# Double-buffering the per-chunk state rows in the edge pass, with per-chunk loads of the window bases and a bf16 penalty table to make room

A Trainium2 kernel in raw Bass, reviewed for correctness before it was run.

## The reference

~~~python
import numpy as np
import jax
import jax.numpy as jnp
def _softmax(x, axis=-1):
    return jax.nn.softmax(x, axis=axis)
def _gelu(x):
    return jax.nn.gelu(x, approximate=True)
def _silu(x):
    return jax.nn.silu(x)
def _sigmoid(x):
    return jax.nn.sigmoid(x)
def _layernorm(x, axis=-1, eps=1e-05):
    m = jnp.mean(x, axis=axis, keepdims=True)
    v = jnp.var(x, axis=axis, keepdims=True)
    return (x - m) / jnp.sqrt(v + eps)
def _scatter_add(tgt, idx, src, axis=0):
    return tgt.at[idx].add(src)
def _segment_sum(src, seg, n):
    return jax.ops.segment_sum(src, seg, n)
kernel_name = 'mk_gnn_preln_d1_gnn_r8_719f78'
def setup_inputs(seed: int=0):
    np.random.seed(seed)
    _w = jnp.asarray
    def _rec_inputs():
        import jax
        import jax.numpy as jnp
        _gk = jax.random.key(seed)
        x = -0.000202 + 1 * jax.random.normal(jax.random.fold_in(_gk, 1), (12500, 128), jnp.float32)
        _s = jax.random.randint(jax.random.fold_in(_gk, 2), (100000,), 0, 12500, jnp.int32)
        _d = jax.random.randint(jax.random.fold_in(_gk, 3), (100000,), 0, 12500, jnp.int32)
        _loop = jnp.arange(12500, dtype=jnp.int32)
        src = jnp.concatenate([_s, _d, _loop])
        dst = jnp.concatenate([_d, _s, _loop])
        _o = jnp.argsort(dst, stable=True)
        src = src[_o]
        dst = dst[_o]
        edge_attr_128 = -8.513e-05 + 0.999844 * jax.random.normal(jax.random.fold_in(_gk, 12), (212500, 128), jnp.float32)
        edge_weight1 = jax.random.uniform(jax.random.fold_in(_gk, 13), (212500, 1), jnp.float32, 0.0, 0.999998)
        return (x, src, dst, edge_attr_128, edge_weight1)
    x, src, dst, edge_attr_128, edge_weight1 = _rec_inputs()
    def _L0_gnn_setup():
        import jax, jax.numpy as jnp
        import numpy as np
        import math
        NUM_HEADS = 8
        HEAD_DIM = 16
        SCALE = 1.0 / math.sqrt(HEAD_DIM)
        def _segment_softmax(logits, seg, num):
            m = jax.ops.segment_max(logits, seg, num_segments=num)
            m = jax.lax.stop_gradient(jnp.where(jnp.isfinite(m), m, 0.0))
            e = jnp.exp(logits - m[seg])
            den = jax.ops.segment_sum(e, seg, num_segments=num)
            den = jnp.where(den == 0, 1.0, den)
            return e / den[seg]
        key = jax.random.key(seed)
        ks = jax.random.split(key, 9)
        N, E, F = (6250, 80000, 128)
        node_h = jax.random.normal(ks[0], (N, F), jnp.float32)
        edge_h = jax.random.normal(ks[1], (E, F), jnp.float32)
        distance = jax.random.uniform(ks[2], (E, 1), jnp.float32, minval=0.1, maxval=1.0)
        src = jax.random.randint(ks[3], (E,), 0, N, jnp.int32)
        dst = jax.random.randint(ks[4], (E,), 0, N, jnp.int32)
        def lin(k):
            kw, kb = jax.random.split(k)
            W = jax.random.normal(kw, (F, F), jnp.float32) / math.sqrt(F)
            b = jax.random.normal(kb, (F,), jnp.float32) * 0.02
            return (W, b)
        Wq, bq = lin(ks[5])
        Wk, bk = lin(ks[6])
        Wv, bv = lin(ks[7])
        Wo, bo = lin(ks[8])
        lam = jnp.array(1.0, jnp.float32)
        return dict(node_h=node_h, edge_h=edge_h, distance=distance, Wq=Wq, bq=bq, Wk=Wk, bk=bk, Wv=Wv, bv=bv, Wo=Wo, bo=bo, lam=lam, src=src, dst=dst)
    _L0_gnn_all = _L0_gnn_setup()
    _L0_gnn_in = {k: v for k, v in _L0_gnn_all.items() if k in ('Wq', 'bq', 'Wk', 'bk', 'Wv', 'bv', 'Wo', 'bo', 'lam')}
    del _L0_gnn_all
    return {'x': x, 'src': src, 'dst': dst, 'edge_attr_128': edge_attr_128, 'edge_weight1': edge_weight1, 'L0_gnn_Wq': _L0_gnn_in['Wq'], 'L0_gnn_bq': _L0_gnn_in['bq'], 'L0_gnn_Wk': _L0_gnn_in['Wk'], 'L0_gnn_bk': _L0_gnn_in['bk'], 'L0_gnn_Wv': _L0_gnn_in['Wv'], 'L0_gnn_bv': _L0_gnn_in['bv'], 'L0_gnn_Wo': _L0_gnn_in['Wo'], 'L0_gnn_bo': _L0_gnn_in['bo'], 'L0_gnn_lam': _L0_gnn_in['lam']}
def reference(x, src, dst, edge_attr_128, edge_weight1, L0_gnn_Wq, L0_gnn_bq, L0_gnn_Wk, L0_gnn_bk, L0_gnn_Wv, L0_gnn_bv, L0_gnn_Wo, L0_gnn_bo, L0_gnn_lam):
    import jax
    import jax.numpy as jnp
    def _L0_gnn_ref(node_h, edge_h, distance, Wq, bq, Wk, bk, Wv, bv, Wo, bo, lam, src, dst):
        import jax, jax.numpy as jnp
        import numpy as np
        import math
        NUM_HEADS = 8
        HEAD_DIM = 16
        SCALE = 1.0 / math.sqrt(HEAD_DIM)
        def _segment_softmax(logits, seg, num):
            m = jax.ops.segment_max(logits, seg, num_segments=num)
            m = jax.lax.stop_gradient(jnp.where(jnp.isfinite(m), m, 0.0))
            e = jnp.exp(logits - m[seg])
            den = jax.ops.segment_sum(e, seg, num_segments=num)
            den = jnp.where(den == 0, 1.0, den)
            return e / den[seg]
        N = node_h.shape[0]
        q = (node_h @ Wq.T + bq).reshape(N, NUM_HEADS, HEAD_DIM)
        k = (edge_h @ Wk.T + bk).reshape(-1, NUM_HEADS, HEAD_DIM)
        v = (node_h @ Wv.T + bv).reshape(N, NUM_HEADS, HEAD_DIM)
        qs, qd = (q[src], q[dst])
        in_m = jnp.sum(qs * k, axis=-1)
        out_m = jnp.sum(qd * k, axis=-1)
        diag_m = jnp.sum(qs * qd, axis=-1)
        att = jnp.power(distance, lam)
        score = (_segment_softmax(in_m * SCALE, dst, N) + _segment_softmax(out_m * SCALE, dst, N) + _segment_softmax(diag_m * SCALE, dst, N)) * att
        h = jax.ops.segment_sum(score[..., None] * v[dst], dst, num_segments=N)
        h = h.reshape(N, NUM_HEADS * HEAD_DIM)
        out = h @ Wo.T + bo
        return jax.nn.leaky_relu(out, negative_slope=0.1)
    h = jnp.maximum(_layernorm(x, axis=-1), 0.0)
    x = x + _L0_gnn_ref(h, edge_attr_128, edge_weight1, L0_gnn_Wq, L0_gnn_bq, L0_gnn_Wk, L0_gnn_bk, L0_gnn_Wv, L0_gnn_bv, L0_gnn_Wo, L0_gnn_bo, L0_gnn_lam, src, dst)
    return x
_drawn_inputs = setup_inputs
def setup_inputs(seed=0):
    import zlib
    import numpy as np
    out = dict(_drawn_inputs(seed))
    spreads = {}
    factors = {'L0_gnn_bq': 40.855, 'L0_gnn_bk': 64.0, 'L0_gnn_bv': 3.508, 'L0_gnn_bo': 5.336}
    for name, (base, spread) in spreads.items():
        noise = np.random.default_rng([zlib.crc32(name.encode()), seed]).standard_normal(out[name].shape)
        drawn = base * np.exp(spread * noise) if base else spread * noise
        out[name] = jnp.asarray(drawn.astype(out[name].dtype))
    for name, factor in factors.items():
        out[name] = (out[name] * factor).astype(out[name].dtype)
    return out
~~~

## The kernel before

This version passed the check below.

Parts that the change does not touch are left out, as marked.

~~~python
from contextlib import ExitStack
import concourse.bass as bass
from concourse import mybir
ALU = mybir.AluOpType
ACT = mybir.ActivationFunctionType
AX_X = mybir.AxisListType.X
F32 = mybir.dt.float32
I32 = mybir.dt.int32
BF16 = mybir.dt.bfloat16
P = 128
N, E, F = 12500, 212500, 128
H, D = 8, 16
SCALE = 1.0 / D ** 0.5
EPS = 1e-5
SLOPE = 0.1
NT = -(-N // P)
NPAD = P * NT
HALF = NT // 14
NSTEP = NT // HALF
NCH = -(-E // (P * P))
T = NCH * P
EPAD = P * T
SUP = 16
NSUP = P // SUP
GRP = 4
NG = SUP // GRP
CH = 3 * H
CPS = CH // NSUP
W1 = P + 1
ROW = 3 * CH
BIG = 1e30
NN = NT + 1
NCOL = NCH * NSUP
LB = 11
NB = NN // LB
TINY = 2.0 ** -63
assert NCOL >= NN and NB * LB == NN and NB % 2
def need(eng, sem, n):
    if not isinstance(n, int) or n > 0:
        eng.wait_ge(sem, n)
def gnn_kernel(nc, x, idx, dst_rows, dst_prev, dst_first, ea, dist, wqvT, bqv, wkT, bk, woT, bo, lam, ident_in,
               iota_in, square_in, out):
    q_tab = nc.dram_tensor("q_tab", (NPAD + P, F), F32, kind="Internal").ap()
    near_tab = nc.dram_tensor("near_tab", (3, EPAD), BF16, kind="Internal").ap()
    v_tab = nc.dram_tensor("v_tab", (NPAD, F), F32, kind="Internal").ap()
    state = nc.dram_tensor("state", (EPAD, ROW), F32, kind="Internal").ap()
# ... lines 47 to 51 left out
    with ExitStack() as ctx:
        def sb(name, shape, dt=F32):
            return ctx.enter_context(nc.sbuf_tensor(name, shape, dt))
        def sem(name):
            return ctx.enter_context(nc.semaphore(name))
        ident = sb("ident", [P, P])
        wk_sb = sb("wk_sb", [P, F])
        bk3_sb = sb("bk3_sb", [3, GRP * F], BF16)
        ones3_sb = sb("ones3_sb", [3, P], BF16)
        square_sb = sb("square_sb", [5, P], BF16)
        bases = sb("bases", [1, T], I32)
        first_f = sb("first_f", [P, T])
        nid = sb("nid", [P, NCOL + 1])
        nidh = sb("nidh", [P, NCOL])
        pen = sb("pen", [P, T])
        att = sb("att", [P, T])
        last_i = sb("last_i", [P, NT + 1], I32)
        has = sb("has", [P, NT])
        fix_i = sb("fix_i", [P, 1], I32)
        whole_pen = sb("whole_pen", [P, 1])
        cont_pen = sb("cont_pen", [P, 1])
        node_pass(nc, locals())
        rows = sb("rows", [P, P, ROW])
        edge_pass(nc, locals(), rows)
        finish_runs(nc, locals(), rows)
        out_pass(nc, locals())
def node_pass(nc, env):
    ident, wk_sb, bk3_sb, ones3_sb, square_sb, bases, first_f, nid, nidh = (env[k] for k in (
        "ident", "wk_sb", "bk3_sb", "ones3_sb", "square_sb", "bases", "first_f", "nid", "nidh"))
    pen, att, fix_i, whole_pen, cont_pen = (env[k] for k in ("pen", "att", "fix_i", "whole_pen", "cont_pen"))
    x_v, q_v, v_v, q_tab, dst_rows, dst_prev, dst_first, near_tab = (env[k] for k in (
        "x_v", "q_v", "v_v", "q_tab", "dst_rows", "dst_prev", "dst_first", "near_tab"))
    NLOAD = 9
    with ExitStack() as ctx:
        def sb(name, shape, dt=F32):
            return ctx.enter_context(nc.sbuf_tensor(name, shape, dt))
        def psum(name, shape):
            return ctx.enter_context(nc.psum_tensor(name, shape, F32))
        def sem(name):
            return ctx.enter_context(nc.semaphore(name))
# ... lines 92 to 102 left out
        qv_ps = psum("qv_ps", [P, 8, 2 * F])
        dst_i = sb("dst_i", [P, 2, T], I32)
        dst_f = sb("dst_f", [P, T])
        prev_f = sb("prev_f", [P, T])
        same = sb("same", [P, T])
        first_i = sb("first_i", [P, T], I32)
        dist_sb = sb("dist_sb", [P, T])
        lnd = sb("lnd", [P, T])
# ... lines 111 to 144 left out
        dst_in = sem("dst_in")
        first_in = sem("first_in")
        step = sem("step")
        ln_ready = sem("ln_ready")
# ... lines 149 to 151 left out
        bk_out = sem("bk_out")
        near_ready = sem("near_ready")
        near_out = sem("near_out")
        zeros_ready = sem("zeros_ready")
        block = ctx.enter_context(nc.Block())
        @block.sync
        def _(sp):
            sp.dma_start(dst_i[:, 0, :], dst_rows.rearrange("(p c) i -> p (c i)", p=P)).then_inc(dst_in, 16)
            sp.dma_start(dst_i[:, 1, :], dst_prev).then_inc(dst_in, 16)
            sp.dma_start(first_i[:, :], dst_first.to_broadcast([P, T])).then_inc(first_in, 16)
            sp.dma_start(bases[:, :], dst_first).then_inc(first_in, 16)
            sp.dma_start(ident[:, :], env["ident_in"]).then_inc(consts, 16)
            sp.dma_start(nid[:, :], env["iota_in"]).then_inc(consts, 16)
            sp.dma_start(wqv_sb[:, :], env["wqvT"]).then_inc(consts, 16)
            sp.dma_start(bqv_sb[:, :], env["bqv"].to_broadcast([P, 2 * F])).then_inc(consts, 16)
            sp.dma_start(wk_sb[:, :], env["wkT"]).then_inc(consts, 16)
            sp.dma_start(bk_f[:, :], env["bk"]).then_inc(consts, 16)
            sp.dma_start(square_sb[:, :], env["square_in"]).then_inc(consts, 16)
            sp.dma_start(lam_sb[:, :], env["lam"].to_broadcast([P, 1])).then_inc(consts, 16)
            sp.dma_start(dist_sb[:, :], env["dist"]).then_inc(consts, 16)
            def step_pair(w):
                for b in range(2):
                    k = 2 * w + b
                    need(sp, h_ready, k - 1)
                    sp.dma_start(xs[:, b, :, :], x_v[:, bass.ds(k * HALF * F, HALF * F)]).then_inc(x_in[b], 16)
            def store_pair(w):
                for b in range(2):
                    k = 2 * w + b
                    sp.wait_ge(qv_copied, k + 1)
                    sp.dma_start(q_v[:, bass.ds(k * HALF * F, HALF * F)], qs[:, b, :, :]).then_inc(q_out[b], 16)
                    sp.dma_start(v_v[:, bass.ds(k * HALF * F, HALF * F)], vs[:, b, :, :]).then_inc(q_out[b], 16)
            step_pair(0)
            with sp.Fori(1, NSTEP // 2) as w:
                step_pair(w)
                store_pair(w - 1)
            store_pair(NSTEP // 2 - 1)
            sp.wait_ge(bk_ready, 1)
            for j in range(3):
                for g in range(GRP):
                    sp.dma_start(bk3_sb[j:j + 1, g * F:(g + 1) * F], bk_parts[:, j, :]).then_inc(bk_out, 16)
            sp.wait_ge(zeros_ready, 1)
            sp.dma_start(q_tab[NPAD:NPAD + P, :], zeros[:, :]).then_inc(bk_out, 16)
# ... lines 194 to 197 left out
            sp.wait_ge(near_out, 48)
            sp.wait_ge(bk_out, 16 * (3 * GRP + 1))
            for b in range(2):
                sp.wait_ge(q_out[b], 32 * (NSTEP // 2))
# ... lines 202 to 242 left out
        def _(dve):
            nc.vector.memset(eps_sb[:, :], EPS).then_inc(made, 1)
            nc.vector.memset(ones3_sb[:, :], 1.0).then_inc(made, 1)
            nc.vector.memset(zeros[:, :], 0.0).then_inc(zeros_ready, 1)
            def normalise(k, b):
# ... lines 248 to 262 left out
            def take_qv(k, w, b):
                dve.wait_ge(qv_ready, k + 1)
                need(dve, q_out[b], 32 * w)
                for o, c0 in ((qs, 0), (vs, F)):
                    c = nc.vector.tensor_tensor(o[:, b, :, :], qv_ps[:, 0:HALF, c0:c0 + F],
                                                bqv_sb[:, None, c0:c0 + F].to_broadcast([P, HALF, F]), ALU.add)
                c.then_inc(qv_copied, 1)
            def pair(w):
                for b in range(2):
                    k = 2 * w + b
                    node_stats(k, w, b)
                    normalise(k, b)
                    take_qv(k, w, b)
            dve.wait_ge(first_in, 32)
            nc.vector.tensor_copy(first_f[:, :], first_i[:, :]).then_inc(step, 1)
            dve.wait_ge(consts, 16 * NLOAD)
            nc.vector.tensor_scalar(nidh[:, :], nid[:, 0:NCOL], 0.5, None, ALU.add).then_inc(step, 1)
            dve.wait_ge(dst_in, 32)
            nc.vector.tensor_copy(dst_f[:, :], dst_i[:, 0, :]).then_inc(step, 1)
            nc.vector.tensor_copy(prev_f[:, :], dst_i[:, 1, :]).then_inc(step, 1)
            dve.wait_ge(step, 4)
            nc.vector.tensor_scalar(clipped[:, :], dist_sb[:, :], TINY, None, ALU.max).then_inc(clipped_ready, 1)
            nc.vector.tensor_scalar(lam0[:, :], lam_sb[:, :], 0.0, None, ALU.is_le).then_inc(step, 1)
            nc.vector.tensor_tensor(same[:, :], dst_f[:, :], prev_f[:, :], ALU.is_equal).then_inc(step, 1)
            dve.wait_ge(step, 6)
            nc.vector.tensor_scalar(pen[:, :], same[:, :], -1.0, BIG, ALU.add, ALU.mult).then_inc(step, 1)
            nc.vector.tensor_copy(nfirst[:, 1:2], dst_f[:, 0:1]).then_inc(step, 1)
            dve.wait_ge(step, 8)
            nc.vector.tensor_tensor(prev_f[:, :], dst_f[:, :], nfirst[:, 1:2].to_broadcast([P, T]), ALU.is_equal
                                    ).then_inc(step, 1)
            dve.wait_ge(step, 9)
            nc.vector.tensor_reduce(nfirst[:, 0:1], prev_f[:, :], AX_X, ALU.add).then_inc(step, 1)
            nc.vector.tensor_copy(cont_pen[:, :], pen[:, 0:1]).then_inc(step, 1)
            dve.wait_ge(step, 11)
            nc.vector.tensor_scalar(nfirst[:, 2:3], nfirst[:, 0:1], float(T), -1.0, ALU.is_equal, ALU.add
                                    ).then_inc(step, 1)
            dve.wait_ge(step, 12)
            nc.vector.scalar_tensor_tensor(out=whole_pen[:, :], in0=nfirst[:, 2:3], scalar=BIG, in1=cont_pen[:, :],
                                           op0=ALU.mult, op1=ALU.add).then_inc(step, 1)
            nc.vector.tensor_tensor(nfirst[:, 3:4], nfirst[:, 0:1], nid[:, NCOL:NCOL + 1], ALU.add).then_inc(step, 1)
            dve.wait_ge(step, 14)
            nc.vector.tensor_copy(fix_i[:, :], nfirst[:, 3:4]).then_inc(step, 1)
# ... lines 305 to 317 left out
            nc.vector.tensor_tensor(rel[:, :].rearrange("p (c i) -> p c i", i=P),
                                    dst_f[:, :].rearrange("p (c i) -> p c i", i=P),
                                    dst_f[:, ::P].unsqueeze(2).to_broadcast([P, NCH, P]), ALU.subtract
                                    ).then_inc(step, 1)
            dve.wait_ge(step, 20)
# ... lines 323 to 329 left out
            dve.wait_ge(step, 24)
            nc.vector.tensor_copy(near[:, 0, :], high_i[:, :]).then_inc(near_ready, 1)
            nc.vector.tensor_copy(near[:, 1, :], low_i[:, :]).then_inc(near_ready, 1)
            nc.vector.tensor_scalar(keep[:, :], dist_sb[:, :], TINY, lam0[:, 0:1], ALU.is_ge, ALU.max
                                    ).then_inc(step, 1)
            dve.wait_ge(step, 25)
            dve.wait_ge(power_ready, 1)
            nc.vector.tensor_tensor(att[:, :], power[:, :], keep[:, :], ALU.mult).then_inc(step, 1)
def edge_pass(nc, env, rows):
    ident, wk_sb, bk3_sb, ones3_sb, square_sb, bases, first_f, nid, nidh = (env[k] for k in (
        "ident", "wk_sb", "bk3_sb", "ones3_sb", "square_sb", "bases", "first_f", "nid", "nidh"))
    pen, att, last_i, has = (env[k] for k in ("pen", "att", "last_i", "has"))
    q_tab, idx, ea, state_v, near_tab, dst_rows = (env[k] for k in (
        "q_tab", "idx", "ea", "state_v", "near_tab", "dst_rows"))
    near_v = near_tab.rearrange("j (p t) -> j p t", p=P)
    with ExitStack() as ctx:
        def sb(name, shape, dt=F32):
            return ctx.enter_context(nc.sbuf_tensor(name, shape, dt))
        def psum(name, shape):
            return ctx.enter_context(nc.psum_tensor(name, shape, F32))
        def sem(name):
            return ctx.enter_context(nc.semaphore(name))
        ea_sb = sb("ea_sb", [P, 2, SUP * P])
        idx_sb = sb("idx_sb", [P, 2, SUP], I32)
        near_sb = sb("near_sb", [5, 2, SUP * P], BF16)
        window = sb("window", [P, NG, GRP, F])
        onehot = sb("onehot", [P, 2, GRP * P])
        qpair = sb("qpair", [P, NG, 2, GRP * F])
        prod = sb("prod", [P, 2, 3, GRP * F])
        logits = sb("logits", [P, 2, CH, P])
        staged = sb("staged", [P, CPS, P])
        pen3 = sb("pen3", [P, CPS, W1])
        terms = sb("terms", [P, 4, CPS, W1])
        sums = sb("sums", [P, 3, CPS, W1])
        diffs = sb("diffs", [P, 2, CPS, P])
        shifted = sb("shifted", [P, CPS, P])
        sign_out = sb("sign_out", [P, T], BF16)
        signs = sb("signs", [P, NCOL])
        tile_f = sb("tile_f", [P, NN])
        tile_i = sb("tile_i", [P, NN], I32)
        tile_b = sb("tile_b", [P, 2, LB], I32)
        cnt = sb("cnt", [P, NN])
        last_f = sb("last_f", [P, NN])
        rows_i = ea_sb[:, :, 0:LB * P].bitcast(I32)
        k_ps = psum("k_ps", [P, 2, GRP * F])
        qd_ps = psum("qd_ps", [P, 2, GRP * F])
        sq_ps = psum("sq_ps", [P, 2, GRP * P])
        t_ps = psum("t_ps", [P, 4, P])
        ea_in = [sem("ea_in0"), sem("ea_in1")]
        idx_in = [sem("idx_in0"), sem("idx_in1")]
        near_in = [sem("near_in0"), sem("near_in1")]
        q_in = [sem(f"q_in{g}") for g in range(NG)]
        window_in = [sem(f"window_in{g}") for g in range(NG)]
        squares_ready = sem("squares_ready")
        onehot_ready = sem("onehot_ready")
        k_ready = sem("k_ready")
        qd_ready = sem("qd_ready")
        qd_copied = sem("qd_copied")
        prods_ready = sem("prods_ready")
# ... lines 389 to 397 left out
        sums_ready = sem("sums_ready")
        rows_ready = sem("rows_ready")
        rows_out = sem("rows_out")
        ones_ready = sem("ones_ready")
        pool_turns = sem("pool_turns1")
        signs_ready = sem("signs_ready")
        step = sem("tile_step")
        batch_ready = sem("batch_ready")
        rows_in = [sem("rows_in0"), sem("rows_in1")]
        rows_used = sem("rows_used")
        le_ready = sem("le_ready")
        print("SBUF left", nc.sbuf_bytes_remaining() if callable(nc.sbuf_bytes_remaining) else nc.sbuf_bytes_remaining)
        block = ctx.enter_context(nc.Block())
        def over_chunks(eng, pair):
            for c in range(2):
                pair(c, 0)
                with eng.Fori(1, NSUP // 2) as h:
                    pair(c, h)
            with eng.Fori(2, NCH) as c:
                pair(c, 0)
                with eng.Fori(1, NSUP // 2) as h:
                    pair(c, h)
        def scanned(c, h, b):
            if isinstance(c, int) and isinstance(h, int) and (c - 1) * NSUP + 2 * h + b < 1:
                return None
            return None if isinstance(c, int) and c == 0 else (c - 1) * NSUP + 2 * h + b - 1
        @block.sync
        def _(sp):
            def pair(c, h):
                for b in range(2):
                    u = c * NSUP + 2 * h + b
                    need(sp, prods_ready, NG * (u - 1))
                    sp.dma_start(idx_sb[:, b, :], idx[bass.ds(u, 1), :, :].rearrange("a p n -> (a p) n")
                                 ).then_inc(idx_in[b], 16)
                    sp.dma_start(near_sb[0:3, b, :].rearrange("j (r i) -> j r i", r=SUP),
                                 near_v[:, bass.ds((2 * h + b) * SUP, SUP), bass.ds(c * P, P)]
                                 ).then_inc(near_in[b], 16)
                    sp.dma_start(ea_sb[:, b, :], ea[bass.ds(u, 1), :, :].rearrange("a p n -> (a p) n")
                                 ).then_inc(ea_in[b], 16)
                    for g in range(NG):
                        _, base = nc.values_load_multi_w_load_instructions(
                            bases[0:1, bass.ds(u * SUP + g * GRP, GRP)], engines=(mybir.EngineType.SP,),
                            min_val=0, max_val=N, skip_runtime_bounds_check_because="dst is a node's number")
                        need(sp, prods_ready, NG * (u - 1) + g + 1)
                        for j in range(GRP):
                            sp.dma_start(window[:, g, j, :], q_tab[bass.ds(base[j], P), :]
                                         ).then_inc(window_in[g], 16)
            sp.wait_ge(ones_ready, 1)
            over_chunks(sp, pair)
        @block.gpsimd
        def _(pool):
            def pair(c, h):
                for b in range(2):
                    w = c * (NSUP // 2) + h
                    u = 2 * w + b
                    pool.wait_ge(idx_in[b], 16 * (w + 1))
                    for g in range(NG):
                        need(pool, prods_ready, NG * (u - 1) + g + 1)
                        pool.sem_inc(pool_turns, 1)
                        for j in range(GRP):
                            pool.indirect_dma_start(
                                out=qpair[:, g, 0, j * F:(j + 1) * F], out_offset=None, in_=q_tab,
                                in_offset=bass.IndirectOffsetOnAxis(
                                    ap=idx_sb[:, b, g * GRP + j:g * GRP + j + 1], axis=0)
                            ).then_inc(q_in[g], 16)
            over_chunks(pool, pair)
            def batch(m, b):
                pool.wait_ge(batch_ready, m + 1)
                pool.sem_inc(pool_turns, 1)
                for j in range(LB):
                    pool.indirect_dma_start(out=rows_i[:, b, j * P:(j + 1) * P], out_offset=None, in_=dst_rows,
                                            in_offset=bass.IndirectOffsetOnAxis(ap=tile_b[:, b, j:j + 1], axis=0)
                                            ).then_inc(rows_in[b], 16)
            with pool.Fori(0, NB // 2) as m:
                batch(2 * m, 0)
                batch(2 * m + 1, 1)
            batch(NB - 1, 0)
        @block.tensor
        def _(pe):
            def squares(n, w, b, g):
# ... lines 478 to 493 left out
            def pick(n, u, g):
                pe.wait_ge(window_in[g], 16 * GRP * (u + 1))
                need(pe, qd_copied, n - 1)
                pe.wait_ge(onehot_ready, n + 1)
# ... lines 498 to 519 left out
            over_chunks(pe, pair)
            with pe.Fori(NCOL - NSUP - 1, NCOL) as v:
                turn(v)
        @block.scalar
        def _(act):
# ... lines 525 to 533 left out
            def count_tiles(u):
                need(act, signs_ready, u)
                nc.scalar.activation(sign_out[:, :], first_f[:, :], ACT.Sign, bias=nidh[:, bass.ds(u, 1)],
                                     scale=-1.0, accum_out=signs[:, bass.ds(u, 1)]).then_inc(signs_ready, 1)
            def stage(v):
                c, s = v // NSUP, v % NSUP
                act.wait_ge(logits_ready, NG * NSUP * (c + 1))
                nc.scalar.copy(staged[:, :, :],
                               logits[:, bass.ds(c % 2, 1), bass.ds(s * CPS, CPS), :].rearrange(
                                   "p a c i -> p (a c) i")).then_inc(staged_ready, 1)
                nc.scalar.copy(pen3[:, :, 1:W1],
                               pen[:, None, bass.ds(c * P, P)].to_broadcast([P, CPS, P]))
                act.wait_ge(rows_ready, v + 1)
                nc.scalar.copy(terms[:, 1:4, :, 0:1].rearrange("p k c o -> p k (c o)"),
                               rows[:, P - 1, :].rearrange("p (k c) -> p k c", k=3)[:, :, bass.ds(s * CPS, CPS)])
            def take_turned(v):
                act.wait_ge(turned, v + 1)
                nc.scalar.copy(terms[:, 1, :, 1:W1], t_ps[:, 0:CPS, :]).then_inc(terms_ready, 1)
            def exps(v):
                act.wait_ge(diffs_ready, v + 1)
                nc.scalar.activation(terms[:, 0:3:2, :, 1:W1], diffs[:, :, :, :], ACT.Exp, scale=SCALE
                                     ).then_inc(exps_ready, 1)
            def take_sums(v, stored=0):
                s = v % NSUP
                act.wait_ge(sums_ready, v + 1)
                need(act, rows_out, 16 * stored)
                nc.scalar.copy(
                    rows[:, :, :].rearrange("p i (k c) -> p k c i", k=3)[:, :, bass.ds(s * CPS, CPS), :],
                    sums[:, :, :, 1:W1]).then_inc(rows_ready, 1)
            def pair(c, h):
                for b in range(2):
                    u = c * NSUP + 2 * h + b
                    v = scanned(c, h, b)
                    n = NG * u
                    pick_mask(n, 0)
                    pick_mask(n + 1, 1)
                    if v is not None:
                        stage(v)
                    take_qd(n, u, 0)
                    if v is not None:
                        take_turned(v)
                    pick_mask(n + 2, 2)
                    take_qd(n + 1, u, 1)
                    if v is not None:
                        exps(v)
                    pick_mask(n + 3, 3)
                    take_qd(n + 2, u, 2)
                    count_tiles(u)
                    take_qd(n + 3, u, 3)
                    if v is not None:
                        take_sums(v, c - 1 if isinstance(h, int) and b == 1 else 0)
                        if isinstance(h, int) and b == 0:
                            store(c - 2)
            def store(c):
                act.wait_ge(rows_ready, NSUP * (c + 1) + 1)
                act.dma_start(state_v[:, bass.ds(c * P * ROW, P * ROW)],
                              rows[:, :, :].rearrange("p i r -> p (i r)")).then_inc(rows_out, 16)
            def unit(v, stored=0):
                stage(v)
                take_turned(v)
                exps(v)
                take_sums(v, stored)
            act.wait_ge(ones_ready, 3)
            over_chunks(act, pair)
            unit(NCOL - NSUP - 1)
            store(NCH - 2)
            unit(NCOL - NSUP, NCH - 1)
            with act.Fori(NCOL - NSUP + 1, NCOL) as v:
                unit(v)
            store(NCH - 1)
            act.wait_ge(rows_out, 16 * NCH)
        @block.vector
        def _(dve):
            nc.vector.memset(near_sb[:, :, :], 1.0).then_inc(ones_ready, 1)
            nc.vector.memset(rows[:, P - 1, 0:CH], -BIG)
            nc.vector.memset(rows[:, P - 1, CH:ROW], 0.0).then_inc(rows_ready, 1)
            nc.vector.memset(pen3[:, :, 0:1], -BIG).then_inc(ones_ready, 1)
            nc.vector.memset(terms[:, 0, :, 0:1], 0.0).then_inc(ones_ready, 1)
            def products(c, h, b, g):
                u = c * NSUP + 2 * h + b
                n = NG * u + g
                dve.wait_ge(q_in[g], 16 * GRP * (u + 1))
                need(dve, logits_ready, n - 1)
                dve.wait_ge(k_ready, n + 1)
                dve.wait_ge(qd_copied, n + 1)
                nc.vector.tensor_tensor(prod[:, g % 2, 0:2, :],
                                        k_ps[:, g % 2, :].unsqueeze(1).to_broadcast([P, 2, GRP * F]),
                                        qpair[:, g, :, :], ALU.mult)
                nc.vector.tensor_tensor(prod[:, g % 2, 2, :], qpair[:, g, 0, :], qpair[:, g, 1, :], ALU.mult
                                        ).then_inc(prods_ready, 1)
            def logits_of(c, h, b, g):
                dve.wait_ge(prods_ready, NG * (c * NSUP + 2 * h + b) + g + 1)
                if isinstance(h, int) and h + b + g == 0 and (not isinstance(c, int) or c > 1):
                    dve.wait_ge(staged_ready, NSUP * (c - 1))
                o = logits[:, bass.ds(c % 2, 1), :, bass.ds((2 * h + b) * SUP + g * GRP, GRP)].rearrange(
                    "p o (a c) r -> p (o a) r c", a=3)
                nc.vector.tensor_reduce(o, prod[:, g % 2, :, :].rearrange("p a (r c d) -> p a r c d", r=GRP, d=D),
                                        AX_X, ALU.add).then_inc(logits_ready, 1)
            def running_max(v):
                dve.wait_ge(rows_ready, v + 1)
                dve.wait_ge(terms_ready, v + 1)
                nc.vector.tensor_tensor_scan(sums[:, 0, :, :].rearrange("p c i -> p (c i)"),
                                             pen3[:, :, :].rearrange("p c i -> p (c i)"),
                                             terms[:, 1, :, :].rearrange("p c i -> p (c i)"), -BIG, ALU.add, ALU.max
                                             ).then_inc(max_ready, 1)
                dve.wait_ge(max_ready, v + 1)
# ... lines 640 to 671 left out
            over_chunks(dve, pair)
            dve.wait_ge(signs_ready, NCOL)
            nc.vector.tensor_scalar(last_f[:, :], signs[:, 0:NN], 0.5, T // 2 - 1.0, ALU.mult, ALU.add
                                    ).then_inc(step, 1)
# ... lines 676 to 680 left out
            def hand_over(m, b):
                nc.vector.tensor_copy(tile_b[:, b, :], tile_i[:, bass.ds(m * LB, LB)]).then_inc(batch_ready, 1)
            hand_over(0, 0)
            hand_over(1, 1)
# ... lines 685 to 688 left out
            def count(m, b, done):
# ... lines 690 to 694 left out
                dve.wait_ge(le_ready, m + 1)
                nc.vector.tensor_reduce(cnt[:, bass.ds(m * LB, LB)], le, AX_X, ALU.add).then_inc(rows_used, 1)
            def two_counts(m):
                for b in range(2):
                    count(2 * m + b, b, 16 * LB * (m + 1))
                    hand_over(2 * m + b + 2, b)
            dve.wait_ge(logits_ready, NG * NCOL)
            two_counts(0)
            with dve.Fori(1, NB // 2 - 1) as m:
# ... lines 704 to 714 left out
def finish_runs(nc, env, rows):
    ident, fix_i, whole_pen, cont_pen, state = (env[k] for k in (
        "ident", "fix_i", "whole_pen", "cont_pen", "state"))
    with ExitStack() as ctx:
        def sb(name, shape, dt=F32):
            return ctx.enter_context(nc.sbuf_tensor(name, shape, dt))
        def psum(name, shape):
            return ctx.enter_context(nc.psum_tensor(name, shape, F32))
        def sem(name):
            return ctx.enter_context(nc.semaphore(name))
# ... lines 725 to 737 left out
        fixed = sb("fixed", [P, 3, CH])
        ends_ps = psum("ends_ps", [P, 2, 4, P])
        carry_ps = psum("carry_ps", [P, 4, P])
        fix_in = sem("fix_in")
# ... lines 742 to 754 left out
        def _(pool):
            pool.indirect_dma_start(out=fix[:, :, :].rearrange("p k c -> p (k c)"), out_offset=None, in_=state,
                                    in_offset=bass.IndirectOffsetOnAxis(ap=fix_i[:, 0:1], axis=0)
                                    ).then_inc(fix_in, 16)
            pool.wait_ge(fixed_ready, 1)
            pool.indirect_dma_start(out=state, out_offset=bass.IndirectOffsetOnAxis(ap=fix_i[:, 0:1], axis=0),
                                    in_=fixed[:, :, :].rearrange("p k c -> p (k c)"), in_offset=None
                                    ).then_inc(fix_out, 16)
            pool.wait_ge(fix_out, 16)
        @block.tensor
        def _(pe):
            for k in range(3):
                nc.tensor.transpose(ends_ps[0:CH, 0, k, :], rows[:, P - 1, k * CH:(k + 1) * CH], ident[:, :])
            pe.wait_ge(pens_ready, 2)
            nc.tensor.transpose(ends_ps[0:CH, 1, 0, :], pens[:, 0, :], ident[:, :])
            nc.tensor.transpose(ends_ps[0:CH, 1, 1, :], pens[:, 1, :], ident[:, :]).then_inc(ends_turned, 1)
            pe.wait_ge(carry_ready, 3)
            for k in range(3):
                t = nc.tensor.transpose(carry_ps[:, k, 0:CH], carry_t[:, k, :], ident[0:CH, 0:CH])
            t.then_inc(carry_turned, 1)
        @block.scalar
        def _(act):
# ... lines 777 to 781 left out
        def _(dve):
            nc.vector.tensor_copy(pens[:, 0, :], whole_pen[:, 0:1].to_broadcast([P, CH])).then_inc(pens_ready, 1)
            nc.vector.tensor_copy(pens[:, 1, :], cont_pen[:, 0:1].to_broadcast([P, CH])).then_inc(pens_ready, 1)
            nc.vector.memset(open_[:, 0, 0:1], -BIG)
            nc.vector.memset(open_[:, 1:3, 0:1], 0.0)
            dve.wait_ge(ends_turned, 1)
            nc.vector.tensor_copy(ends[:, 0:3, :], ends_ps[0:CH, 0, 0:3, :])
            nc.vector.tensor_copy(ends[:, 3:5, :], ends_ps[0:CH, 1, 0:2, :]).then_inc(dve_step, 1)
            dve.wait_ge(dve_step, 1)
            nc.vector.tensor_tensor_scan(open_[:, 0, 1:W1], ends[:, 3, :], ends[:, 0, :], -BIG, ALU.add, ALU.max
                                         ).then_inc(dve_step, 1)
            dve.wait_ge(dve_step, 2)
# ... lines 794 to 829 left out
def out_pass(nc, env):
    ident, last_i, has, state, x_v, v_v, out_v = (env[k] for k in (
        "ident", "last_i", "has", "state", "x_v", "v_v", "out_v"))
    with ExitStack() as ctx:
        def sb(name, shape, dt=F32):
            return ctx.enter_context(nc.sbuf_tensor(name, shape, dt))
        def psum(name, shape):
            return ctx.enter_context(nc.psum_tensor(name, shape, F32))
        def sem(name):
            return ctx.enter_context(nc.semaphore(name))
# ... lines 840 to 872 left out
        def _(sp):
            def load(w):
                for b in range(2):
                    k = 2 * w + b
                    need(sp, res_ready, k - 1)
                    sp.dma_start(xs[:, b, :, :], x_v[:, bass.ds(k * HALF * F, HALF * F)]).then_inc(in_sem[b], 16)
                    sp.dma_start(vs[:, b, :, :], v_v[:, bass.ds(k * HALF * F, HALF * F)]).then_inc(in_sem[b], 16)
            sp.dma_start(wo_sb[:, :], env["woT"]).then_inc(wo_in, 16)
            sp.dma_start(bo_sb[:, :], env["bo"].to_broadcast([P, F])).then_inc(wo_in, 16)
            load(0)
            with sp.Fori(1, NSTEP // 2) as w:
# ... lines 884 to 918 left out
        def _(act):
# ... lines 920 to 922 left out
            def store(k, b):
                act.wait_ge(res_ready, k + 1)
                act.dma_start(out_v[:, bass.ds(k * HALF * F, HALF * F)], res[:, b, :, :]).then_inc(res_out[b], 16)
            copy(0, 0)
            copy(1, 1)
# ... lines 928 to 937 left out
        def _(dve):
# ... lines 939 to 961 left out
            def finish(k, w, b):
                dve.wait_ge(z_ready, k + 1)
                nc.vector.tensor_tensor(z[:, :, :], z_ps[:, b, 0:HALF, :],
                                        bo_sb[:, None, :].to_broadcast([P, HALF, F]), ALU.add).then_inc(z_step, 1)
                dve.wait_ge(z_step, k + 1)
                nc.vector.scalar_tensor_tensor(out=y[:, :, :], in0=z[:, :, :], scalar=SLOPE, in1=z[:, :, :],
# ... lines 968 to 991 left out
def kernel(**inputs):
    import ml_dtypes
    import numpy as np
    import concourse.bacc as bacc
    from concourse.bass_utils import run_bass_kernel_spmd
    def padded(a, rows, value):
        tail = np.full((rows - a.shape[0],) + a.shape[1:], value, a.dtype)
        return np.concatenate([a, tail])
    g = {k: np.asarray(v) for k, v in inputs.items()}
    src = padded(g["src"], EPAD, 0)
    dst = padded(g["dst"], EPAD, N)
    before = np.concatenate([np.full(1, -1, dst.dtype), dst[:-1]])
    one, at = np.ones(P, np.int64), np.arange(P)
    def by_tile(a):
        return a.reshape(NSUP, SUP, NCH, P).transpose(2, 0, 3, 1).reshape(NCH * NSUP, P, SUP)
    ea = padded(g["edge_attr_128"], EPAD, 0).reshape(NSUP, SUP, NCH, P, F).transpose(2, 0, 4, 1, 3)
    arrays = {
        "x": padded(g["x"], NPAD, 0),
        "idx": by_tile(src),
        "dst_rows": dst.reshape(P * NCH, P),
        "dst_prev": before.reshape(P, T),
        "dst_first": dst[::P].reshape(P, NCH).T.reshape(1, NCH * P),
        "ea": ea.reshape(NCH * NSUP, F, SUP * P),
        "dist": padded(g["edge_weight1"], EPAD, 1).reshape(P, T),
        "wqvT": np.concatenate([g["L0_gnn_Wq"].T, g["L0_gnn_Wv"].T], axis=1),
        "bqv": np.concatenate([g["L0_gnn_bq"], g["L0_gnn_bv"]]).reshape(1, 2 * F),
        "wkT": g["L0_gnn_Wk"].T,
        "bk": g["L0_gnn_bk"].reshape(1, F),
        "woT": g["L0_gnn_Wo"].T,
        "bo": g["L0_gnn_bo"].reshape(1, F),
        "lam": g["L0_gnn_lam"].reshape(1, 1),
        "ident": np.eye(P, dtype=np.float32),
        "iota": np.concatenate([np.arange(P)[:, None] * NT + np.arange(-1, NCOL - 1)[None, :],
                                np.arange(P)[:, None] * T - 1], axis=1).astype(np.float32),
        "square": np.stack([one, one, -2 * one * at, at * at // 256 * 256, at * at % 256]).astype(ml_dtypes.bfloat16),
# ... lines 1027 to 1029 left out
    for name, a in arrays.items():
        a = np.ascontiguousarray(a)
        feeds[f"in_{name}"] = a
        args.append(nc.dram_tensor(f"in_{name}", a.shape, mybir.dt.from_np(a.dtype), kind="ExternalInput").ap())
    args.append(nc.dram_tensor("out_0", (NPAD, F), F32, kind="ExternalOutput").ap())
# ... lines 1035 to 1038 left out
~~~

## The change

The edge pass keeps the scan results of one chunk in `rows` and stores them to `state` by DMA. The change gives `rows` two slots, so that the next chunk's sums can be written while the previous chunk's store is still running. To pay for the extra 36 KiB per partition, `bases` becomes a two-slot buffer refilled per chunk on the sync queue, and `pen` becomes bf16. `BIG` becomes a power of two so that bf16 holds it exactly.

~~~diff
--- before.py
+++ after.py
@@ -27,9 +27,9 @@
 CH = 3 * H
 CPS = CH // NSUP
 W1 = P + 1
 ROW = 3 * CH
-BIG = 1e30
+BIG = 2.0 ** 100
 NN = NT + 1
 NCOL = NCH * NSUP
 LB = 11
 NB = NN // LB
@@ -58,27 +58,26 @@
         wk_sb = sb("wk_sb", [P, F])
         bk3_sb = sb("bk3_sb", [3, GRP * F], BF16)
         ones3_sb = sb("ones3_sb", [3, P], BF16)
         square_sb = sb("square_sb", [5, P], BF16)
-        bases = sb("bases", [1, T], I32)
         first_f = sb("first_f", [P, T])
         nid = sb("nid", [P, NCOL + 1])
         nidh = sb("nidh", [P, NCOL])
-        pen = sb("pen", [P, T])
+        pen = sb("pen", [P, T], BF16)
         att = sb("att", [P, T])
         last_i = sb("last_i", [P, NT + 1], I32)
         has = sb("has", [P, NT])
         fix_i = sb("fix_i", [P, 1], I32)
         whole_pen = sb("whole_pen", [P, 1])
         cont_pen = sb("cont_pen", [P, 1])
         node_pass(nc, locals())
-        rows = sb("rows", [P, P, ROW])
+        rows = sb("rows", [P, 2, P, ROW])
         edge_pass(nc, locals(), rows)
         finish_runs(nc, locals(), rows)
         out_pass(nc, locals())
 def node_pass(nc, env):
-    ident, wk_sb, bk3_sb, ones3_sb, square_sb, bases, first_f, nid, nidh = (env[k] for k in (
-        "ident", "wk_sb", "bk3_sb", "ones3_sb", "square_sb", "bases", "first_f", "nid", "nidh"))
+    ident, wk_sb, bk3_sb, ones3_sb, square_sb, first_f, nid, nidh = (env[k] for k in (
+        "ident", "wk_sb", "bk3_sb", "ones3_sb", "square_sb", "first_f", "nid", "nidh"))
     pen, att, fix_i, whole_pen, cont_pen = (env[k] for k in ("pen", "att", "fix_i", "whole_pen", "cont_pen"))
     x_v, q_v, v_v, q_tab, dst_rows, dst_prev, dst_first, near_tab = (env[k] for k in (
         "x_v", "q_v", "v_v", "q_tab", "dst_rows", "dst_prev", "dst_first", "near_tab"))
     NLOAD = 9
@@ -157,10 +156,9 @@
         @block.sync
         def _(sp):
             sp.dma_start(dst_i[:, 0, :], dst_rows.rearrange("(p c) i -> p (c i)", p=P)).then_inc(dst_in, 16)
             sp.dma_start(dst_i[:, 1, :], dst_prev).then_inc(dst_in, 16)
-            sp.dma_start(first_i[:, :], dst_first.to_broadcast([P, T])).then_inc(first_in, 16)
-            sp.dma_start(bases[:, :], dst_first).then_inc(first_in, 16)
+            sp.dma_start(first_i[:, :], dst_first[:, 0:T].to_broadcast([P, T])).then_inc(first_in, 16)
             sp.dma_start(ident[:, :], env["ident_in"]).then_inc(consts, 16)
             sp.dma_start(nid[:, :], env["iota_in"]).then_inc(consts, 16)
             sp.dma_start(wqv_sb[:, :], env["wqvT"]).then_inc(consts, 16)
             sp.dma_start(bqv_sb[:, :], env["bqv"].to_broadcast([P, 2 * F])).then_inc(consts, 16)
@@ -272,9 +270,9 @@
                     k = 2 * w + b
                     node_stats(k, w, b)
                     normalise(k, b)
                     take_qv(k, w, b)
-            dve.wait_ge(first_in, 32)
+            dve.wait_ge(first_in, 16)
             nc.vector.tensor_copy(first_f[:, :], first_i[:, :]).then_inc(step, 1)
             dve.wait_ge(consts, 16 * NLOAD)
             nc.vector.tensor_scalar(nidh[:, :], nid[:, 0:NCOL], 0.5, None, ALU.add).then_inc(step, 1)
             dve.wait_ge(dst_in, 32)
@@ -335,13 +333,14 @@
             dve.wait_ge(step, 25)
             dve.wait_ge(power_ready, 1)
             nc.vector.tensor_tensor(att[:, :], power[:, :], keep[:, :], ALU.mult).then_inc(step, 1)
 def edge_pass(nc, env, rows):
-    ident, wk_sb, bk3_sb, ones3_sb, square_sb, bases, first_f, nid, nidh = (env[k] for k in (
-        "ident", "wk_sb", "bk3_sb", "ones3_sb", "square_sb", "bases", "first_f", "nid", "nidh"))
+    ident, wk_sb, bk3_sb, ones3_sb, square_sb, first_f, nid, nidh = (env[k] for k in (
+        "ident", "wk_sb", "bk3_sb", "ones3_sb", "square_sb", "first_f", "nid", "nidh"))
     pen, att, last_i, has = (env[k] for k in ("pen", "att", "last_i", "has"))
     q_tab, idx, ea, state_v, near_tab, dst_rows = (env[k] for k in (
         "q_tab", "idx", "ea", "state_v", "near_tab", "dst_rows"))
+    dst_first = env["dst_first"]
     near_v = near_tab.rearrange("j (p t) -> j p t", p=P)
     with ExitStack() as ctx:
         def sb(name, shape, dt=F32):
             return ctx.enter_context(nc.sbuf_tensor(name, shape, dt))
@@ -349,8 +348,9 @@
             return ctx.enter_context(nc.psum_tensor(name, shape, F32))
         def sem(name):
             return ctx.enter_context(nc.semaphore(name))
         ea_sb = sb("ea_sb", [P, 2, SUP * P])
+        bases = sb("bases", [1, 2, P], I32)
         idx_sb = sb("idx_sb", [P, 2, SUP], I32)
         near_sb = sb("near_sb", [5, 2, SUP * P], BF16)
         window = sb("window", [P, NG, GRP, F])
         onehot = sb("onehot", [P, 2, GRP * P])
@@ -375,8 +375,9 @@
         qd_ps = psum("qd_ps", [P, 2, GRP * F])
         sq_ps = psum("sq_ps", [P, 2, GRP * P])
         t_ps = psum("t_ps", [P, 4, P])
         ea_in = [sem("ea_in0"), sem("ea_in1")]
+        bases_in = sem("bases_in")
         idx_in = [sem("idx_in0"), sem("idx_in1")]
         near_in = [sem("near_in0"), sem("near_in1")]
         q_in = [sem(f"q_in{g}") for g in range(NG)]
         window_in = [sem(f"window_in{g}") for g in range(NG)]
@@ -408,13 +409,13 @@
         le_ready = sem("le_ready")
         print("SBUF left", nc.sbuf_bytes_remaining() if callable(nc.sbuf_bytes_remaining) else nc.sbuf_bytes_remaining)
         block = ctx.enter_context(nc.Block())
         def over_chunks(eng, pair):
-            for c in range(2):
+            for c in range(3):
                 pair(c, 0)
                 with eng.Fori(1, NSUP // 2) as h:
                     pair(c, h)
-            with eng.Fori(2, NCH) as c:
+            with eng.Fori(3, NCH) as c:
                 pair(c, 0)
                 with eng.Fori(1, NSUP // 2) as h:
                     pair(c, h)
         def scanned(c, h, b):
@@ -422,9 +423,16 @@
                 return None
             return None if isinstance(c, int) and c == 0 else (c - 1) * NSUP + 2 * h + b - 1
         @block.sync
         def _(sp):
+            def load_bases(c):
+                sp.dma_start(bases[0:1, bass.ds(c % 2, 1), :].rearrange("p a n -> p (a n)"),
+                             dst_first[:, bass.ds(c * P, P)]).then_inc(bases_in, 16)
             def pair(c, h):
+                if isinstance(h, int):
+                    sp.wait_ge(bases_in, 16 * (c + 1))
+                    if not isinstance(c, int) or c > 0:
+                        load_bases(c + 1)
                 for b in range(2):
                     u = c * NSUP + 2 * h + b
                     need(sp, prods_ready, NG * (u - 1))
                     sp.dma_start(idx_sb[:, b, :], idx[bass.ds(u, 1), :, :].rearrange("a p n -> (a p) n")
@@ -435,16 +443,21 @@
                     sp.dma_start(ea_sb[:, b, :], ea[bass.ds(u, 1), :, :].rearrange("a p n -> (a p) n")
                                  ).then_inc(ea_in[b], 16)
                     for g in range(NG):
                         _, base = nc.values_load_multi_w_load_instructions(
-                            bases[0:1, bass.ds(u * SUP + g * GRP, GRP)], engines=(mybir.EngineType.SP,),
+                            bases[0:1, bass.ds(c % 2, 1), bass.ds((2 * h + b) * SUP + g * GRP, GRP)].rearrange(
+                                "p a n -> p (a n)"), engines=(mybir.EngineType.SP,),
                             min_val=0, max_val=N, skip_runtime_bounds_check_because="dst is a node's number")
                         need(sp, prods_ready, NG * (u - 1) + g + 1)
                         for j in range(GRP):
                             sp.dma_start(window[:, g, j, :], q_tab[bass.ds(base[j], P), :]
                                          ).then_inc(window_in[g], 16)
             sp.wait_ge(ones_ready, 1)
+            load_bases(0)
+            sp.wait_ge(bases_in, 16)
+            load_bases(1)
             over_chunks(sp, pair)
+            sp.wait_ge(bases_in, 16 * (NCH + 1))
         @block.gpsimd
         def _(pool):
             def pair(c, h):
                 for b in range(2):
@@ -544,22 +557,24 @@
                 nc.scalar.copy(pen3[:, :, 1:W1],
                                pen[:, None, bass.ds(c * P, P)].to_broadcast([P, CPS, P]))
                 act.wait_ge(rows_ready, v + 1)
                 nc.scalar.copy(terms[:, 1:4, :, 0:1].rearrange("p k c o -> p k (c o)"),
-                               rows[:, P - 1, :].rearrange("p (k c) -> p k c", k=3)[:, :, bass.ds(s * CPS, CPS)])
+                               rows[:, bass.ds((c + 1) % 2, 1), P - 1, :].rearrange("p a (k c) -> p (a k) c", k=3)[
+                                   :, :, bass.ds(s * CPS, CPS)])
             def take_turned(v):
                 act.wait_ge(turned, v + 1)
                 nc.scalar.copy(terms[:, 1, :, 1:W1], t_ps[:, 0:CPS, :]).then_inc(terms_ready, 1)
             def exps(v):
                 act.wait_ge(diffs_ready, v + 1)
                 nc.scalar.activation(terms[:, 0:3:2, :, 1:W1], diffs[:, :, :, :], ACT.Exp, scale=SCALE
                                      ).then_inc(exps_ready, 1)
             def take_sums(v, stored=0):
-                s = v % NSUP
+                c, s = v // NSUP, v % NSUP
                 act.wait_ge(sums_ready, v + 1)
                 need(act, rows_out, 16 * stored)
                 nc.scalar.copy(
-                    rows[:, :, :].rearrange("p i (k c) -> p k c i", k=3)[:, :, bass.ds(s * CPS, CPS), :],
+                    rows[:, bass.ds(c % 2, 1), :, :].rearrange("p a i (k c) -> p (a k) c i", k=3)[
+                        :, :, bass.ds(s * CPS, CPS), :],
                     sums[:, :, :, 1:W1]).then_inc(rows_ready, 1)
             def pair(c, h):
                 for b in range(2):
                     u = c * NSUP + 2 * h + b
@@ -580,15 +595,17 @@
                     take_qd(n + 2, u, 2)
                     count_tiles(u)
                     take_qd(n + 3, u, 3)
                     if v is not None:
-                        take_sums(v, c - 1 if isinstance(h, int) and b == 1 else 0)
+                        first = isinstance(h, int) and b == 1 and not isinstance(c, int)
+                        take_sums(v, c - 2 if first and (not isinstance(c, int) or c > 2) else 0)
                         if isinstance(h, int) and b == 0:
                             store(c - 2)
             def store(c):
                 act.wait_ge(rows_ready, NSUP * (c + 1) + 1)
                 act.dma_start(state_v[:, bass.ds(c * P * ROW, P * ROW)],
-                              rows[:, :, :].rearrange("p i r -> p (i r)")).then_inc(rows_out, 16)
+                              rows[:, bass.ds(c % 2, 1), :, :].rearrange("p a i r -> p (a i r)")
+                              ).then_inc(rows_out, 16)
             def unit(v, stored=0):
                 stage(v)
                 take_turned(v)
                 exps(v)
@@ -596,18 +613,18 @@
             act.wait_ge(ones_ready, 3)
             over_chunks(act, pair)
             unit(NCOL - NSUP - 1)
             store(NCH - 2)
-            unit(NCOL - NSUP, NCH - 1)
+            unit(NCOL - NSUP, NCH - 2)
             with act.Fori(NCOL - NSUP + 1, NCOL) as v:
                 unit(v)
             store(NCH - 1)
             act.wait_ge(rows_out, 16 * NCH)
         @block.vector
         def _(dve):
             nc.vector.memset(near_sb[:, :, :], 1.0).then_inc(ones_ready, 1)
-            nc.vector.memset(rows[:, P - 1, 0:CH], -BIG)
-            nc.vector.memset(rows[:, P - 1, CH:ROW], 0.0).then_inc(rows_ready, 1)
+            nc.vector.memset(rows[:, 1, P - 1, 0:CH], -BIG)
+            nc.vector.memset(rows[:, 1, P - 1, CH:ROW], 0.0).then_inc(rows_ready, 1)
             nc.vector.memset(pen3[:, :, 0:1], -BIG).then_inc(ones_ready, 1)
             nc.vector.memset(terms[:, 0, :, 0:1], 0.0).then_inc(ones_ready, 1)
             def products(c, h, b, g):
                 u = c * NSUP + 2 * h + b
@@ -763,9 +780,9 @@
             pool.wait_ge(fix_out, 16)
         @block.tensor
         def _(pe):
             for k in range(3):
-                nc.tensor.transpose(ends_ps[0:CH, 0, k, :], rows[:, P - 1, k * CH:(k + 1) * CH], ident[:, :])
+                nc.tensor.transpose(ends_ps[0:CH, 0, k, :], rows[:, (NCH - 1) % 2, P - 1, k * CH:(k + 1) * CH], ident[:, :])
             pe.wait_ge(pens_ready, 2)
             nc.tensor.transpose(ends_ps[0:CH, 1, 0, :], pens[:, 0, :], ident[:, :])
             nc.tensor.transpose(ends_ps[0:CH, 1, 1, :], pens[:, 1, :], ident[:, :]).then_inc(ends_turned, 1)
             pe.wait_ge(carry_ready, 3)
@@ -1009,9 +1026,9 @@
         "x": padded(g["x"], NPAD, 0),
         "idx": by_tile(src),
         "dst_rows": dst.reshape(P * NCH, P),
         "dst_prev": before.reshape(P, T),
-        "dst_first": dst[::P].reshape(P, NCH).T.reshape(1, NCH * P),
+        "dst_first": padded(dst[::P].reshape(P, NCH).T.reshape(NCH * P), (NCH + 2) * P, N).reshape(1, (NCH + 2) * P),
         "ea": ea.reshape(NCH * NSUP, F, SUP * P),
         "dist": padded(g["edge_weight1"], EPAD, 1).reshape(P, T),
         "wqvT": np.concatenate([g["L0_gnn_Wq"].T, g["L0_gnn_Wv"].T], axis=1),
         "bqv": np.concatenate([g["L0_gnn_bq"], g["L0_gnn_bv"]]).reshape(1, 2 * F),
~~~

## The check

The check is the build for the chip, then a run in the instruction-level simulator with its race detector on. The run must end, and the outputs must be finite and agree with the reference within bounds. The ways it can end:

A. it passes
B. a data race: two accesses to the same memory (SBUF, PSUM or DRAM) that nothing orders, a PSUM bank conflict among them
C. a semaphore race: a wait that different increments can meet, or an increment or clear that is not ordered with a wait and can change what the wait sees
D. deadlock or hang: instructions wait on each other for ever, whether the build finds the cycle, the simulator stops, or the run times out
E. NaN or inf turns up in an output or on the way
F. wrong values: finite, but they differ from the reference by more than the check allows
G. a read of memory that was never written or still holds another tile's data, or an access out of bounds
H. the build refuses the kernel: no space, an operand or instruction that the hardware rules do not allow, or a check of the builder such as low-precision accumulation
I. the chip stops the program with an error

## The review, before the run

Constants: NCH = 13, NSUP = 8, NCOL = 104, T = 1664, ROW = 72.

**SBUF space.** `rows` grows from 36864 to 73728 bytes per partition. Globals fall to about 20.8 KB, and the edge pass needs about 115.2 KB including the new `bases`. The total is about 209.8 KB, against the about 212,800 bytes that remain of 224 KiB after the DMA scratch. It fits with about 3 KB spare, and would not fit with an fp32 `pen`.

**Numerics.** `pen` is 0 or -2^100, both exact in bf16. The reads of `pen` shown are converting copies to fp32. The scan still has ample headroom. Safe.

**`bases`.** Load 0 is waited for before load 1 is issued. Chunk c waits for `16 * (c + 1)`, and for c ≥ 1 exactly loads 0..c have been issued by then. It then loads c+1 into the slot that chunk c-1 finished reading. The reads are SP register loads whose values address earlier DMAs on the same sequencer. There are 14 loads and the last wait is 224. Load 13 ends at 1792 of 1920 columns. Safe, with a small doubt over how the detector treats a register load followed by a DMA write.

**`first_in`.** One DMA remains, and the wait dropped to 16. Safe.

**Slots of `rows`.** Chunk k writes slot k % 2, and `stage` reads the carry from `(c + 1) % 2`. Chunk 0 reads slot 1, where the memsets now write. `finish_runs` reads slot 12 % 2 = 0, which is correct. `rows_ready >= v + 1` covers the carry written eight units earlier. The views merge only a size-1 dimension, as the `logits` views already did.

**`over_chunks` with three static chunks.** `scanned` and the `staged_ready` condition take c = 2 as an int. The `rows_out` wait is skipped for int c, which is right because chunks 0 and 1 fill fresh slots.

**`rows_out`, the least trusted place.** Before the change, `take_sums` waited for `16 * (c - 1)` when exactly c-1 stores had been issued. The wait therefore meant that every store had landed, and only one store was ever in flight.

Now `pair(c, 0)` at b = 0 issues `store(c - 2)`. At b = 1 it waits for `16 * (c - 2)`, by which time c-1 stores have been issued. The wait is meant to say that `store(c - 3)`, which reads the slot about to be overwritten, is done.

Take c = 3. `store(0)` is issued in chunk 2 with no wait after it, because int c passes 0. `store(1)` is issued in `pair(3, 0)` at b = 0. Then `need(act, rows_out, 16 * stored)` waits for 16. Both stores increment the one `rows_out`, and nothing orders the completion of `store(0)` before the issue of `store(1)`.

The Trainium skill's DMA page says that a DMA's 16 is the sum of separate engine completions, that completion is not FIFO per issuing engine, and that in-flight slots need separate semaphores. Fifteen increments from `store(0)` and one from `store(1)` meet the wait. ACT would then overwrite slot 0 while it is still being read.

The same holds for each dynamic c up to 12, and for `unit(NCOL - NSUP, NCH - 2)`. That call waits for 176 with 12 stores (192) issued.

The store's own wait on `rows_ready` concerns ACT's copies, not the earlier DMA. No other wait on `rows_out` closes the gap: the preceding one, in chunk c-1, covers only stores up to c-4. In simulated time the older store probably ends long before, so values should be right. An ordering-based detector need not accept that.

The other double-buffered DMA streams shown use a semaphore per slot (`ea_in`, `idx_in`, `q_out`, `rows_in`, `res_out`), or serialise as `bases_in` does. `rows_out` is the exception.

**Deadlock.** Every wait target is reachable: 13 stores reach 208, and each wait needs only stores issued earlier in ACT's program. Safe.

Chances: A 20%, B 12%, C 58%, D 2%, E 1%, F 2%, G 1%, H 4%, I 0%.

Forecast: C

## The result

The version failed with a semaphore race.

~~~text
SemaphoreRace: Activation (I-8995) waits for semaphore $160 rows_out >= 16, which can be met by Activation (I-5979) (incremented it to 16) and also by Activation (I-6327) (incremented it to 32): on hardware the wait may pass after either.
~~~

## The repair

A later version passed the same check. Against the failing version:

~~~diff
--- before.py
+++ after.py
@@ -561,22 +561,21 @@
                                rows[:, bass.ds((c + 1) % 2, 1), P - 1, :].rearrange("p a (k c) -> p (a k) c", k=3)[
                                    :, :, bass.ds(s * CPS, CPS)])
             def take_turned(v):
                 act.wait_ge(turned, v + 1)
                 nc.scalar.copy(terms[:, 1, :, 1:W1], t_ps[:, 0:CPS, :]).then_inc(terms_ready, 1)
             def exps(v):
                 act.wait_ge(diffs_ready, v + 1)
                 nc.scalar.activation(terms[:, 0:3:2, :, 1:W1], diffs[:, :, :, :], ACT.Exp, scale=SCALE
                                      ).then_inc(exps_ready, 1)
-            def take_sums(v, stored=0):
+            def take_sums(v):
                 c, s = v // NSUP, v % NSUP
                 act.wait_ge(sums_ready, v + 1)
-                need(act, rows_out, 16 * stored)
                 nc.scalar.copy(
                     rows[:, bass.ds(c % 2, 1), :, :].rearrange("p a i (k c) -> p (a k) c i", k=3)[
                         :, :, bass.ds(s * CPS, CPS), :],
                     sums[:, :, :, 1:W1]).then_inc(rows_ready, 1)
             def pair(c, h):
                 for b in range(2):
                     u = c * NSUP + 2 * h + b
                     v = scanned(c, h, b)
                     n = NG * u
@@ -590,38 +589,37 @@
                     pick_mask(n + 2, 2)
                     take_qd(n + 1, u, 1)
                     if v is not None:
                         exps(v)
                     pick_mask(n + 3, 3)
                     take_qd(n + 2, u, 2)
                     count_tiles(u)
                     take_qd(n + 3, u, 3)
                     if v is not None:
-                        first = isinstance(h, int) and b == 1 and not isinstance(c, int)
-                        take_sums(v, c - 2 if first and (not isinstance(c, int) or c > 2) else 0)
+                        take_sums(v)
                         if isinstance(h, int) and b == 0:
                             store(c - 2)
             def store(c):
                 act.wait_ge(rows_ready, NSUP * (c + 1) + 1)
+                need(act, rows_out, 16 * c)
                 act.dma_start(state_v[:, bass.ds(c * P * ROW, P * ROW)],
                               rows[:, bass.ds(c % 2, 1), :, :].rearrange("p a i r -> p (a i r)")
                               ).then_inc(rows_out, 16)
-            def unit(v, stored=0):
+            def unit(v):
                 stage(v)
                 take_turned(v)
                 exps(v)
-                take_sums(v, stored)
+                take_sums(v)
             act.wait_ge(ones_ready, 3)
             over_chunks(act, pair)
             unit(NCOL - NSUP - 1)
             store(NCH - 2)
-            unit(NCOL - NSUP, NCH - 2)
-            with act.Fori(NCOL - NSUP + 1, NCOL) as v:
+            with act.Fori(NCOL - NSUP, NCOL) as v:
                 unit(v)
             store(NCH - 1)
             act.wait_ge(rows_out, 16 * NCH)
         @block.vector
         def _(dve):
             nc.vector.memset(near_sb[:, :, :], 1.0).then_inc(ones_ready, 1)
             nc.vector.memset(rows[:, 1, P - 1, 0:CH], -BIG)
             nc.vector.memset(rows[:, 1, P - 1, CH:ROW], 0.0).then_inc(rows_ready, 1)
             nc.vector.memset(pen3[:, :, 0:1], -BIG).then_inc(ones_ready, 1)
~~~

## Which parts matter

Each of these was run through the same check:

- only the part of the repair at lines 599 to 600 (from `first = isinstance(h, int) and b == 1 and not isinstance(c, int)`) of the failing version: failed with a data race ("RaceCondition: Single-core race (core 0) / WRITE(rows) without proper synchronization with prior op READ(rows) that updates rows_out to 16, but this WRITE only waited on rows_out >= 0. The prior op is SDMA packets on HWDGE queue of Activation (qActDynamicHW) engines 0,1,2,3,4,5,6,7,8,9,10,11,12,13,14,15 (#0 on engine 0). / Prior Instruction I-5979 : ACT DMACopy wait:S[rows_ready]>=9 out=[dt.float32@state_set:[[119808, 128], [1, 9216]]] in=[dt.float32@rows_set:[[18432, 128], [1, 9216]]] queue=qActDynamicHW mode=Copy oob_is_err=True cce_op=AluOpType.bypass")
- only the part of the repair at lines 605 to 605 (from `act.dma_start(state_v[:, bass.ds(c * P * ROW, P * ROW)],`) of the failing version: passed the check
- only the part of the repair at lines 612 to 612 (from `take_sums(v, stored)`) of the failing version: failed with a semaphore race, as before
- only the part of the repair at lines 617 to 618 (from `unit(NCOL - NSUP, NCH - 2)`) of the failing version: failed with a semaphore race, as before

## Why

**The fault.** Two stores can be in flight on the one semaphore `rows_out`, while a wait needs the older of them. The lines are `take_sums(v, c - 2 if first and (not isinstance(c, int) or c > 2) else 0)`, the call `store(c - 2)`, and `need(act, rows_out, 16 * stored)`.

**Before the change**, `take_sums` waited for `16 * (c - 1)` at b = 1 of `pair(c, 0)`, when exactly c-1 stores had been issued. Every issued store had to land, so the wait could be met in one way only. The second slot of `rows` was meant to let the newest store keep running, so the target fell by one store.

**The order on ACT, counted out.**
1. In the static chunk c = 2, `pair(2, 0)` issues `store(0)` at b = 0. The take at b = 1 passes `stored` = 0, so it does not wait on `rows_out`.
2. In the first dynamic trip, c = 3, `pair(3, 0)` issues `store(1)` at b = 0. `store` waits only for `rows_ready`, which counts engine writes into `rows` and says nothing about `store(0)`.
3. At b = 1 the take waits for 16 × (3 - 2) = 16, before chunk 2's sums go into slot 0. `store(0)` reads that slot.

The instructions in the message can be identified:
- Only c = 3 yields a wait for 16. The `unit` call waits for 176 and the last wait is for 208.
- The part run prints I-5979 with `wait:S[rows_ready]>=9`. Since `NSUP * (c + 1) + 1` is 9 only for c = 0, it is `store(0)`.
- I-6327 brings the count to 32, so it is the second store, `store(1)`.

Nothing orders the completion of I-5979 before the issue of I-6327, so increments of either can meet the wait.

**What removes it.** The part at line 605, `need(act, rows_out, 16 * c)` inside `store`, passed alone. When `store(c)` reaches it, exactly c stores have been issued, so 16c means that all of them have landed. At most one store is then in flight.

This is a cure. In `pair(c, 0)`, `store(c - 2)` first waits for `16 * (c - 2)`, so `store(c - 3)` has landed before ACT goes on at b = 1 to overwrite the same slot. The newest store still runs beside the next chunk's work. The old wait in `take_sums` asks for the same number and is already met.

**The other parts.**
- Lines 599 to 600 alone remove the wait of the dynamic chunks and put nothing in its place. That run ended in a data race: the write "only waited on rows_out >= 0" against the read by I-5979. The wait was needed; it was ambiguous rather than superfluous.
- Line 612 alone, and lines 617 to 618 alone, change the epilogue and leave the wait at c = 3 as it was. The semaphore race stayed.

With line 605 in place, these and the deletion of `need(act, rows_out, 16 * stored)` are tidying. The whole repair passed with all of them.

**Not settled.** Whether the later waits (32 at c = 4, up to 176 in `unit`) would each be reported is not shown: the tool names only the wait for 16; by the same count they are ambiguous too. A semaphore per slot of `rows` was not run. The rest of the change (`bases`, the bf16 `pen`, `BIG`) plays no part in the message, and the version with line 605 added keeps it all.

## On a chip

It could do harm on a chip: the Trainium skill's DMA page reports that with two DMAs in flight on one semaphore a wait can pass before the earlier one has fully landed, and ACT would then overwrite slot 0 of `rows` while `store(0)` still reads it, putting wrong rows into `state`. By the code, `store(0)` has about a chunk of work in which to finish before `store(1)` is issued, so the harm needs an engine that lags that long. No chip run is shown.

## The review in hindsight

The review was right in letter and place. The deciding step was to count the stores issued at the moment of the wait as well as the value awaited: before the change "exactly c-1 stores had been issued" against a wait for `16 * (c - 1)`, after it the same number issued against `16 * (c - 2)`. The c = 3 case it worked through is the one the tool reports: a wait for 16 with `store(0)` and `store(1)` both able to meet it.

It also closed the escape that would have made the code sound. It noted that the store's wait on `rows_ready` "concerns ACT's copies, not the earlier DMA", and that the preceding `rows_out` wait covers only older stores. The passing part run puts its wait in exactly that gap, before the store is issued.

It explained the hazard by single engine completions, fifteen from one store and one from the other. The tool's message speaks of whole increments, to 16 and to 32. The two accounts agree on the missing order, so this is no real flaw.

## What to carry to other kernels

When a buffer goes from one slot to two, recount every wait on its DMA semaphore: how many DMAs have been issued when the wait runs, and how many it asks for. If more have been issued than it asks for, and nothing made the earlier ones land before the newer one was issued, a newer DMA can meet it; either wait for all earlier ones before issuing the next, which passed here, or use one semaphore per in-flight slot, as the DMA page advises, and in both cases check that a slot's own DMA has been waited for before the slot is written again. Deleting the ambiguous wait with nothing in its place turned the semaphore race into a data race here.
